# A change to a kernel

A Trainium2 kernel in raw Bass. Each change is traced through the code before it is run; then its result is given, and at the end why.

## The inputs

From the reference program:

~~~python
kernel_name = 'mk_vit_tower_cls_d2_tok_img768_r4_f15d80'
~~~

The reference program's inputs, by name, type and shape:

~~~text
x: float32 [16, 3, 96, 96]
cls_tok: float32 [1, 1, 192]
L0_tok_W: float32 [192, 768]
L0_tok_b: float32 [192]
L0_attn_qkv_w: float32 [576, 192]
L0_attn_qkv_b: float32 [576]
L0_attn_grassman_scale: float32 []
L0_attn_conv_w: float32 [12, 24]
L0_attn_conv_b: float32 [12]
L0_attn_proj_w: float32 [192, 192]
L0_attn_proj_b: float32 [192]
L0_ffn_W1_w: float32 [192, 576]
L0_ffn_W1_b: float32 [576]
L0_ffn_W2_w: float32 [192, 192]
L0_ffn_W2_b: float32 [192]
L0_ffn_r_w: float32 [192, 8]
L0_ffn_r_b: float32 [8]
L0_ffn_fc_w: float32 [8, 192, 768]
L0_ffn_fc_b: float32 [8, 768]
L0_ffn_proj_w: float32 [8, 768, 192]
L0_ffn_proj_b: float32 [8, 192]
L0_ffn_ln1_w: float32 [192]
L0_ffn_ln1_b: float32 [192]
L0_ffn_ln2_w: float32 [192]
L0_ffn_ln2_b: float32 [192]
L1_attn_w_qkv: float32 [576, 192]
L1_attn_w_proj: float32 [192, 192]
L1_attn_b_proj: float32 [192]
L1_ffn_w_router: float32 [192, 8]
L1_ffn_wi: float32 [8, 192, 768]
L1_ffn_wo: float32 [8, 768, 192]
~~~

## The kernel

This version passes the check below. Parts that the changes do not touch are left out, as marked.

~~~python
from contextlib import ExitStack
import numpy as np
import concourse.bass as bass
from concourse import mybir
F32 = mybir.dt.float32
U32 = mybir.dt.uint32
I32 = mybir.dt.int32
ALU = mybir.AluOpType
ACT = mybir.ActivationFunctionType
AX = mybir.AxisListType.X
IMAGES, TOKENS, DIM, HEADS, HD = 16, 37, 192, 12, 16
PATCHES = 36
T = IMAGES // 2
HALF = 64
KC = 2
C = DIM // KC
HC = HEADS // KC
PAIRS = HC // 2
COLS = T * TOKENS
ALLC = 2 * COLS
PK = 6
FF = 768
FC = FF // 128
EXPERTS = 8
NCH = 10
CH = 4
NP = NCH * CH
CAP = 23
SLOTS = T * CAP
QI = IMAGES // 4
QCOLS = QI * TOKENS
MATS = 2 * 2 * KC * T
R_QKVB = 0
R_PROJB = R_QKVB + 3 * DIM
R_W1B = R_PROJB + DIM
R_W2B = R_W1B + 2 * DIM
R_RB = R_W2B + DIM
R_BP = R_RB + EXPERTS
R_ALL = R_BP + DIM
Q_QKB = 0
Q_VB = Q_QKB + 4
Q_LN1W = Q_VB + 2
Q_LN1B = Q_LN1W + 2
Q_LN2W = Q_LN1B + 2
Q_LN2B = Q_LN2W + 2
Q_PB = Q_LN2B + 2
Q_FCB = Q_PB + 2 * EXPERTS
Q_GS = Q_FCB + FC * EXPERTS
Q_CB = Q_GS + 1
Q_CW = Q_CB + 1
Q_TB = Q_CW + 2 * HEADS
Q_CLS = Q_TB + KC
Q_ALL = Q_CLS + KC
K_ID = 0
K_TRI = K_ID + 128
K_VALID = K_TRI + 128
K_ONE = K_VALID + 128
K_II = K_ONE + 128
K_PAIR = K_II + 64
K_NEG = K_PAIR + 32
K_HEAD = K_NEG + 32
K_E1 = K_HEAD + HC
K_DN = K_E1 + 128
K_I8 = K_DN + NCH
K_I23 = K_I8 + EXPERTS
K_EYE = K_I23 + CAP
K_HALF = K_EYE + 256
K_CODE = K_HALF + 2
K_CODE3 = K_CODE + 4 * EXPERTS
K_MEANV = K_CODE3 + EXPERTS
K_MEANC = K_MEANV + 128
K_ALL = K_MEANC + 128
def vit_tower(nc, patches, tok_w, rows, cols, consts, qkv_w, proj_w, w1, w2, r_w, fc_w, pr_w,
              qkv2_w, proj2_w, router_w, wi, wo, scratch, out):
    ctx = ExitStack()
    with ctx:
        def sb(name, shape, dt=F32):
            return ctx.enter_context(nc.sbuf_tensor(name, shape, dt))
        def sem(name):
            return ctx.enter_context(nc.semaphore(name))
        def bc(ap, axis, n):
            v = ap.unsqueeze(axis)
            shape = list(v.shape)
            shape[axis] = n
            return v.broadcast_to(shape)
        PS = ctx.enter_context(nc.psum_tensor("PS", [128, 8, 512], F32))
        P = sb("P", [128, 2 * FC * ALLC])
        Q = sb("Q", [128, 8192])
        M = sb("M", [128, T * CH * 128])
        h = sb("h", [128, T, DIM])
        xn = sb("xn", [128, T, DIM])
        XT = sb("XT", [128, KC, T * 128])
# ... lines 93 to 95 left out
        col = sb("col", [128, Q_ALL])
        con = sb("con", [128, K_ALL])
        qkT = sb("qkT", [128, MATS, NP])
        qt = sb("qt", [128, MATS, NP])
# ... lines 100 to 108 left out
        routw = sb("routw", [128, KC, EXPERTS])
        wi_sb = sb("wi_sb", [128, 2, KC * FF])
        wo_sb = sb("wo_sb", [128, 2, FC * DIM])
        Lc = sb("Lc", [128, 15, 3, 16])
        Pf = sb("Pf", [128, 3 * 64])
# ... lines 114 to 116 left out
        def sm(*shape):
            n = int(np.prod(shape))
            v = small[:, at[0]:at[0] + n]
            at[0] += n
            if len(shape) == 1:
                return v
            names = "abcd"[:len(shape)]
            return v.rearrange(f"p ({' '.join(names)}) -> p {' '.join(names)}",
                               **{x: s for x, s in zip(names, shape)})
# ... lines 126 to 156 left out
        sc16 = sm(EXPERTS)
        ga = sm(EXPERTS)
        g8 = sm(8)
        gi_f = sm(8)
        gone = sm(8)
        gm = sm(EXPERTS)
        sq2 = sm(32)
        sk2 = sm(32)
        lmax = sm(T)
        fcb = sm(2, FC)
        gi = sb("gi", [128, 8], U32)
        Gd = sb("Gd", [16, EXPERTS, IMAGES])
        Gb = sb("Gb", [128, EXPERTS, IMAGES])
        quarters = sm(EXPERTS, 4)
        csum = sm(EXPERTS)
        cmax = sm(EXPERTS)
        several = sm(EXPERTS)
        used_codes = sb("used_codes", [1, 1], I32)
        pr = sb("pr", [128, T, EXPERTS])
        v8 = sb("v8", [128, T, 8])
        i8 = sb("i8", [128, T, 8], U32)
        i8f = sb("i8f", [128, T, 8])
        m12 = sb("m12", [128, 2, T, EXPERTS])
        rank = sb("rank", [128, 2, T, EXPERTS])
        gse = sb("gse", [128, T, EXPERTS])
        ytmp = qkT[:, :, :].rearrange("p m n -> p (m n)")[:, 0:4 * COLS].rearrange("p (i n) -> p i n", i=4)
        patT = P[:, 0:PK * IMAGES * PATCHES].rearrange("p (k n) -> p k n", k=PK)
        BD = P[:, 0:MATS * 32].rearrange("p (m c) -> p m c", m=MATS)
        S2 = P[:, 0:T * 8 * TOKENS].rearrange("p (t n) -> p t n", t=T)
        attnT = P[:, 2368:2368 + T * 512].rearrange("p (t n) -> p t n", t=T)
        BD2 = P[:, 0:32 * 32].rearrange("p (m c) -> p m c", m=32)
        oS = P[:, 3072:3072 + 32 * TOKENS].rearrange("p (m n) -> p m n", m=32)
        O = P[:, 4256:4256 + T * DIM].rearrange("p (t d) -> p t d", t=T)
        hT = [P[:, b * FC * ALLC:(b + 1) * FC * ALLC].rearrange("p (f n) -> p f n", f=FC) for b in range(2)]
        A = Q[:, 0:T * 2 * DIM].rearrange("p (t n) -> p t n", t=T)
        Gs = Q[:, 3072:5120].rearrange("p (m n) -> p m n", m=MATS)
        E = Q[:, 5120:6656].rearrange("p (a r c) -> p a r c", a=3, r=16)
# ... lines 194 to 203 left out
        GE = EXPERTS * CAP
        disp = Q[:, 0:T * GE].rearrange("p (g e c) -> p g e c", g=T, e=EXPERTS)
        comb = Q[:, T * GE:2 * T * GE].rearrange("p (g e c) -> p g e c", g=T, e=EXPERTS)
        xinT = Q[:, 2 * T * GE:4 * T * GE].rearrange("p (k e s) -> p k e s", k=KC, e=EXPERTS)
        combT = Q[:, 4 * T * GE:4 * T * GE + 2048].rearrange("p (g a n) -> p g a n", g=T, a=2)
        BLK = M[:, 0:16 * C].rearrange("p (j c) -> p j c", j=16)
        Mx = M[:, :].rearrange("p (t c a n) -> p t c a n", t=T, c=CH, a=2)
        yT = M[:, 0:2 * T * GE].rearrange("p (k g e c) -> p k g e c", k=KC, g=T, e=EXPERTS)
        hT1 = [P[:, b * FC * SLOTS:(b + 1) * FC * SLOTS].rearrange("p (f n) -> p f n", f=FC) for b in range(2)]
        yG = P[:, 2300:2300 + T * 2 * DIM].rearrange("p (g a n) -> p g a n", g=T, a=2)
        x1q = x1T[:, :, :].rearrange("p k (q n) -> p k q n", q=4)
        accq = acc[:, :, :].rearrange("p k (q n) -> p k q n", q=4)
        Gbq = Gb[:, :, :].rearrange("p e (q i) -> p e q i", q=4)
        fcball = col[:, Q_FCB:Q_FCB + FC * EXPERTS].rearrange("p (e f) -> p e f", f=FC)
        ident = con[:, K_ID:K_ID + 128]
        id96 = con[0:C, K_ID:K_ID + C]
        idpar = con[0:C, K_ID:K_ID + C].rearrange("p (a x) -> p a x", a=PAIRS)
        parity = [con[0:C, K_PAIR + HD * i:K_PAIR + HD * i + 1] for i in range(2)]
        head = [con[0:C, K_HEAD + i:K_HEAD + i + 1] for i in range(HC)]
        eye = con[:, K_EYE:K_EYE + 256].rearrange("p (r c) -> p r c", r=16)
        XTi = XT[0:C, :, :].rearrange("p k (t a n) -> p k t a n", a=2, n=HALF)
        def xt_round(r):
            return r if r < 2 else r + 1
        def xt_bank(e, b):
            return 4 + b if e in (0, 2) else b % 2
        def qk_bank(t):
            return 2 + t % 6
        def emb_in(kc, nh):
            return PS[0:C, 4 + 2 * nh + kc, 0:8 * PATCHES].rearrange("p (x n) -> p x n", n=PATCHES)
        def emb_out(kc, nh):
            return XT[0:C, kc, nh * 512:(nh + 1) * 512].rearrange("p (x n) -> p x n", n=HALF)[:, :, 1:TOKENS]
        def x1_in(b, kc):
            return PS[0:C, 4 + b, kc * 256:(kc + 1) * 256].rearrange("p (x n) -> p x n", n=HALF)[:, :, 0:TOKENS]
        def x1_out(b, kc):
            return x1T[0:C, kc, b * 148:(b + 1) * 148].rearrange("p (x n) -> p x n", n=TOKENS)
        def cq(i, p=C, n=1):
            return col[0:p, i:i + n]
        def qb_out(a, hd):
            return Qblk[0:C, a, :, :, :].rearrange("p m c x -> p (m c) x")[:, :, hd * NCH:(hd + 1) * NCH]
        def qb_in(a):
            return qt[0:C, a * 32:a * 32 + 16, :].rearrange("p m (c n) -> p (m c) n", c=CH)
        NALL = float(IMAGES * TOKENS * DIM)
        QK_BANKS = (0, 1, 4, 5, 2, 3, 6, 7)
        s_col, s_ident, s_const, s_row, s_attw, s_ffnw, s_l1w = [
            sem(n) for n in ("s_col", "s_ident", "s_const", "s_row", "s_attw", "s_ffnw", "s_l1w")]
        s_w = [sem("s_w0"), sem("s_w1")]
        s_v = [sem("s_v0"), sem("s_v1")]
        s_patk = [sem(f"s_patk{k}") for k in range(PK)]
        s_tokw = [sem(f"s_tokw{k}") for k in range(PK)]
        dchain, achain, pchain = sem("dchain"), sem("achain"), sem("pchain")
# ... lines 254 to 272 left out
        s_mixw, s_mixr, s_mix1 = sem("s_mixw"), sem("s_mixr"), sem("s_mix1")
        s_dots, s_s2, s_mixp, s_mixe = sem("s_dots"), sem("s_s2"), sem("s_mixp"), sem("s_mixe")
        s_sub, s_exp, s_att = sem("s_sub"), sem("s_exp"), sem("s_att")
        s_atp, s_atT = sem("s_atp"), sem("s_atT")
        s_av, s_oT = sem("s_av"), sem("s_oT")
        s_prj, s_h = sem("s_prj"), sem("s_h")
        s_w_ps, s_wsub, s_wexp, s_wT = sem("s_w_ps"), sem("s_wsub"), sem("s_wexp"), sem("s_wT")
        s_wv, s_os, s_scr2 = sem("s_wv"), sem("s_os"), sem("s_scr2")
        s_scr = [sem("s_scr0"), sem("s_scr1")]
        s_otp, s_ot = sem("s_otp"), sem("s_ot")
        s_zb = sem("s_zb")
        s_w2p, s_s = sem("s_w2p"), sem("s_s")
        s_gst, s_gps, s_gva, s_gsd, s_gsc = sem("s_gst"), sem("s_gps"), sem("s_gva"), sem("s_gsd"), sem("s_gsc")
        s_x1p, s_x1 = sem("s_x1p"), sem("s_x1")
        s_xbar, s_rps, s_nm, s_ge, s_gd, s_gbp, s_gb = [
            sem(n) for n in ("s_xbar", "s_rps", "s_nm", "s_ge", "s_gd", "s_gbp", "s_gb")]
        s_fcb, s_hp, s_gelu, s_yp, s_ytmp, s_acc, s_bst, s_edone = [
            sem(n) for n in ("s_fcb", "s_hp", "s_gelu", "s_yp", "s_ytmp", "s_acc", "s_bst", "s_edone")]
        s_used = sem("s_used")
        s_x2, s_x2p = sem("s_x2"), sem("s_x2p")
        s_q2, s_q2e, s_kv2, s_kv2e = sem("s_q2"), sem("s_q2e"), sem("s_kv2"), sem("s_kv2e")
        s_kvp, s_kvm, s_bd3, s_o2, s_o2e = sem("s_kvp"), sem("s_kvm"), sem("s_bd3"), sem("s_o2"), sem("s_o2e")
        s_lg, s_lsub, s_lexp, s_m12, s_rk = [sem(n) for n in ("s_lg", "s_lsub", "s_lexp", "s_m12", "s_rk")]
        s_disp, s_comb, s_xip, s_xin, s_ctp, s_ct = [
            sem(n) for n in ("s_disp", "s_comb", "s_xip", "s_xin", "s_ctp", "s_ct")]
        s_h1p, s_relu, s_y1p, s_y1 = sem("s_h1p"), sem("s_relu"), sem("s_y1p"), sem("s_y1")
        s_ygp, s_yg, s_fin, s_res, s_out = [sem(n) for n in ("s_ygp", "s_yg", "s_fin", "s_res", "s_out")]
        def code_of(codes, expert):
            return (codes >> (expert * 3)) & 7
        def quarter_of(codes, expert):
            return (code_of(codes, expert) - 1).with_bounds(min_val=0, max_val=3)
        block = ctx.enter_context(nc.Block())
        @block.sync
        def _(sp):
            for k in range(PK):
                sp.dma_start(tokw[:, k, :], tok_w[:, k, :]).then_inc(s_tokw[k], 16)
                sp.dma_start(patT[:, k, :], patches[:, k, :]).then_inc(s_patk[k], 16)
            sp.dma_start(col[:, :], cols[:, :]).then_inc(s_col, 16)
            sp.dma_start(con[:, 0:K_TRI], consts[:, 0:K_TRI]).then_inc(s_ident, 16)
            sp.dma_start(con[:, K_TRI:K_ALL], consts[:, K_TRI:K_ALL]).then_inc(s_const, 16)
            sp.dma_start(row[:, :], rows.partition_broadcast(128)).then_inc(s_row, 16)
            sp.dma_start(qkvw[0:C, :, :], qkv_w[:, :, :]).then_inc(s_attw, 16)
# ... lines 315 to 318 left out
            for b in range(2):
                sp.dma_start(wi_sb[0:C, b, :], fc_w[b, :, :]).then_inc(s_w[b], 16)
                sp.dma_start(wo_sb[:, b, :], pr_w[b, :, :]).then_inc(s_v[b], 16)
            sp.dma_start(qkv2w[0:C, :, :], qkv2_w[:, :, :]).then_inc(s_l1w, 16)
            sp.dma_start(proj2w[0:C, :, :], proj2_w[:, :, :]).then_inc(s_l1w, 16)
# ... lines 324 to 335 left out
            for b in range(2):
                sp.wait_ge(s_w[b], 16)
                sp.wait_ge(s_v[b], 16)
            sp.wait_ge(s_used, 1)
            codes = sp.value_load(used_codes[0:1, 0:1], min_val=0, max_val=8 ** EXPERTS - 1)
            with sp.Fori(1, EXPERTS // 2) as it:
                for b in range(2):
                    with sp.If(code_of(codes, it * 2 + b) != 0):
                        sp.wait_ge(s_yp, it * 8 + (4 * b - 4))
                        sp.dma_start(wi_sb[0:C, b, :], fc_w[it * 2 + b, :, :]).then_inc(s_w[b], 16)
                        sp.dma_start(wo_sb[:, b, :], pr_w[it * 2 + b, :, :]).then_inc(s_v[b], 16)
                    with sp.Else():
                        sp.wait_ge(s_yp, it * 8 + (4 * b - 4))
                        sp.sem_inc(s_w[b], 16)
                        sp.sem_inc(s_v[b], 16)
            for b in range(2):
                sp.wait_ge(s_yp, 4 * (EXPERTS + b - 1))
                sp.dma_start(wi_sb[0:C, b, :], wi[b, :, :]).then_inc(s_w[b], 16)
                sp.dma_start(wo_sb[:, b, :], wo[b, :, :]).then_inc(s_v[b], 16)
            with sp.Fori(1, EXPERTS // 2) as it:
                for b in range(2):
                    sp.wait_ge(s_edone, it * 2 + b)
                    sp.dma_start(wi_sb[0:C, b, :], wi[it * 2 + b, :, :]).then_inc(s_w[b], 16)
                    sp.dma_start(wo_sb[:, b, :], wo[it * 2 + b, :, :]).then_inc(s_v[b], 16)
            for t in range(T):
                sp.wait_ge(s_res, t + 1)
# ... lines 362 to 365 left out
        def _(po):
            n = [0]
            def link(ins):
                n[0] += 1
                ins.then_inc(pchain, 1)
                po.wait_ge(pchain, n[0])
# ... lines 372 to 392 left out
            F = E[:, :, :, 16:32]
# ... lines 394 to 411 left out
        def _(pe):
            def transposes(r, tiles=range(T)):
                for t in tiles:
                    pe.wait_ge(s_xn, r * T + t + 1)
                    if r >= 1 and t >= 4:
                        pe.wait_ge(s_xt, 4 * xt_round(r) + t // 2 - 1)
                    for kc in range(KC):
                        last = pe.transpose(PS[0:C, xt_bank(xt_round(r), t // 2),
                                               kc * 256 + (t % 2) * 128:kc * 256 + (t % 2) * 128 + 128],
                                            xn[:, t, kc * C:(kc + 1) * C], ident)
                    if t % 2:
                        last.then_inc(s_xtp, 1)
            def projection(ready, per_half, w):
                for t in range(T):
                    if t % 4 == 0:
                        pe.wait_ge(ready, per_half * (t // 4 + 1))
                    for kc in range(KC):
                        last = pe.matmul(PS[:, t, 0:DIM], XT[0:C, kc, t * 128:(t + 1) * 128], w[0:C, kc, :],
                                         start=(kc == 0), stop=(kc == 1))
                    last.then_inc(s_prj, 1)
# ... lines 432 to 456 left out
            pe.matmul(PS[:, 7, HEADS:HEADS + 1], con[0:HEADS, K_E1:K_E1 + 128], col[0:HEADS, Q_CB:Q_CB + 1],
                      start=True, stop=True).then_inc(s_mixr, 1)
            transposes(0, range(4))
            pe.wait_ge(s_attw, 32)
# ... lines 461 to 497 left out
            def top_rows(rows):
                for r in rows:
                    for par in range(2):
                        last = pe.matmul(PS[par * 64:par * 64 + 64, 4 + r // 8, (r % 8) * 48:(r % 8) * 48 + 48],
                                         qkT[0:C, :, r], idpar[:, :, par * 16:par * 16 + 16], start=True, stop=True)
                    if r % 8 == 7:
                        last.then_inc(s_et, 1)
# ... lines 505 to 535 left out
            for t in range(T + 1):
# ... lines 537 to 547 left out
                if t >= 1:
                    pe.wait_ge(s_s2, t)
                    pe.matmul(PS[:, (t - 1) % 4, 0:8 * TOKENS], mixT[:, :, :].rearrange("p k x -> p (k x)"),
                              S2[:, t - 1, :], start=True, stop=True).then_inc(s_mixp, 1)
            for t in range(T + 1):
                if t < T:
# ... lines 554 to 643 left out
            pe.wait_ge(s_gst, 1)
            pe.matmul(PS[:, 0, 0:2], con[:, K_MEANV:K_MEANV + 128], gst, start=True, stop=True).then_inc(s_gps, 1)
            pe.wait_ge(s_xbar, 1)
            for kc in range(KC):
# ... lines 648 to 651 left out
            pe.matmul(PS[0:C, 2, 0:128], con[0:IMAGES, K_ONE:K_ONE + C], Gd[:, :, :].rearrange("p e b -> p (e b)"),
                      start=True, stop=True).then_inc(s_gbp, 1)
            pe.wait_ge(s_gb, 1)
            pe.wait_ge(s_used, 1)
            codes = pe.value_load(used_codes[0:1, 0:1], min_val=0, max_val=8 ** EXPERTS - 1)
            with pe.Fori(0, EXPERTS // 2) as it:
                for b in range(2):
                    with pe.If(code_of(codes, it * 2 + b) > 4):
                        pe.wait_ge(s_w[b], it * 16 + 16)
                        for i in range(2 * FC):
# ... lines 662 to 668 left out
                            last.then_inc(s_hp, 1)
                        pe.wait_ge(s_v[b], it * 16 + 16)
                        pe.wait_ge(s_acc, it * 8 + (4 * b + 1))
                        for i in range(4):
# ... lines 673 to 681 left out
                    with pe.Else():
                        with pe.If(code_of(codes, it * 2 + b) != 0):
                            pe.wait_ge(s_w[b], it * 16 + 16)
                            quarter = quarter_of(codes, it * 2 + b)
                            for f in range(FC):
# ... lines 687 to 692 left out
                                last.then_inc(s_hp, 2)
                            pe.wait_ge(s_v[b], it * 16 + 16)
                            pe.wait_ge(s_acc, it * 8 + (4 * b + 1))
                            for kc in range(KC):
# ... lines 697 to 703 left out
                        with pe.Else():
                            pe.drain().then_inc(s_hp, 2 * FC)
                            pe.drain().then_inc(s_yp, 4)
            pe.sem_inc(s_edone, 1)
            pe.wait_ge(s_gst, 2)
            pe.matmul(PS[:, 0, 0:2], con[0:C, K_MEANC:K_MEANC + 128], gst[0:C], start=True, stop=True).then_inc(s_gps, 1)
            pe.wait_ge(s_x2, 2)
            for t in range(T):
# ... lines 712 to 715 left out
            def k_v(tiles):
                for t in tiles:
                    pe.wait_ge(s_xt, 12 + t // 2 + 1)
                    if t >= 6:
                        pe.wait_ge(s_kv2e, t - 5)
                    else:
                        pe.wait_ge(s_h, T + t + 3)
                    for kc in range(KC):
                        last = pe.matmul(PS[:, qk_bank(t), 0:2 * DIM], XT[0:C, kc, t * 128:(t + 1) * 128],
                                         qkv2w[0:C, kc, DIM:3 * DIM], start=(kc == 0), stop=(kc == 1))
                    last.then_inc(s_kv2, 1)
# ... lines 727 to 742 left out
            for t in range(T):
                pe.wait_ge(s_kv2e, t + 1)
                for kc in range(KC):
                    last = pe.matmul(PS[0:C, 4, (kc * 8 + t) * 2:(kc * 8 + t) * 2 + 2],
                                     Aabs[:, t, kc * C:(kc + 1) * C], con[:, K_HALF:K_HALF + 2], start=True, stop=True)
            last.then_inc(s_kvp, 1)
            pe.wait_ge(s_q2e, 2)
            for a in range(2):
                for kc in range(KC):
                    for t in range(T):
                        for j in range(PAIRS):
                            k0 = kc * C + 32 * j
                            last = pe.matmul(PS[32 * j:32 * j + 32, a, (kc * 8 + t) * 32:(kc * 8 + t) * 32 + 32],
                                             A[a * HALF:a * HALF + TOKENS, t, k0:k0 + 32],
                                             A[a * HALF:a * HALF + TOKENS, t, DIM + k0:DIM + k0 + 32],
                                             start=True, stop=True)
                last.then_inc(s_kvm, 1)
            pe.wait_ge(s_q2e, 4)
            for b in range(4):
                pe.wait_ge(s_bd3, b // 2 + 1)
                for i in range(8):
                    m = b * 8 + i
                    for p in range(PAIRS):
                        last = pe.matmul(PS[32 * p:32 * p + 32, 4 + b, i * TOKENS:(i + 1) * TOKENS],
                                         BD2[32 * p:32 * p + 32, m, :], qT2[32 * p:32 * p + 32, m, :], start=True, stop=True)
                last.then_inc(s_o2, 1)
            pe.wait_ge(s_o2e, 4)
            projection(s_o2e, 2, proj2w)
            transposes(3, range(4))
            for t in range(T):
                if t == 4:
                    transposes(3, range(4, T))
                if t == 0:
                    pe.wait_ge(s_h, 2 * T + 3)
                pe.wait_ge(s_xt, 16 + t // 2 + 1)
                for kc in range(KC):
                    last = pe.matmul(PS[:, 2, t * 8:t * 8 + 8], XT[0:C, kc, t * 128:(t + 1) * 128], routw[0:C, kc, :],
                                     start=(kc == 0), stop=(kc == 1))
            last.then_inc(s_lg, 1)
            pe.wait_ge(s_m12, 1)
            f1 = m12[:, 0].rearrange("p g e -> p (g e)")
            f2 = m12[:, 1].rearrange("p g e -> p (g e)")
            pe.matmul(PS[:, 5, 0:64], con[:, K_TRI:K_TRI + 128], f1, start=True, stop=True)
            pe.matmul(PS[:, 5, 64:128], con[:, K_ONE:K_ONE + 128], f1, start=True, stop=False)
            pe.matmul(PS[:, 5, 64:128], con[:, K_TRI:K_TRI + 128], f2, start=False, stop=True).then_inc(s_rk, 1)
            for g in range(T):
                pe.wait_ge(s_disp, g // 4 + 1)
                for kc in range(KC):
                    last = pe.matmul(PS[0:C, g, kc * GE:(kc + 1) * GE], xn[:, g, kc * C:(kc + 1) * C],
                                     disp[:, g].rearrange("p e c -> p (e c)"), start=True, stop=True)
                last.then_inc(s_xip, 1)
            pe.wait_ge(s_comb, 1)
            for b in range(4):
                pe.wait_ge(s_xin, b + 5)
                for i in range(4):
                    g, hf = 2 * b + i // 2, i % 2
                    src = comb[:, g].rearrange("p e c -> p (e c)")[:, hf * 92:(hf + 1) * 92]
                    last = pe.transpose(PS[0:92, 4 + b, i * 128:(i + 1) * 128], src, ident)
                last.then_inc(s_ctp, 1)
            pe.wait_ge(s_xin, 8)
            with pe.Fori(0, EXPERTS // 2) as it:
                for b in range(2):
                    pe.wait_ge(s_w[b], it * 16 + 80)
                    for i in range(3):
                        for u in range(2):
                            f = 2 * i + u
                            for kc in range(KC):
                                last = pe.matmul(PS[:, 3 * b + i, u * SLOTS:(u + 1) * SLOTS],
                                                 wi_sb[0:C, b, kc * FF + f * 128:kc * FF + (f + 1) * 128],
                                                 xinT[0:C, kc, it * 2 + b, :], start=(kc == 0), stop=(kc == 1))
                        last.then_inc(s_h1p, 1)
                    pe.wait_ge(s_v[b], it * 16 + 80)
                    pe.wait_ge(s_ct, 4)
                    pe.wait_ge(s_y1, it * 2 + (b + 1))
                    for kc in range(KC):
                        for f in range(FC):
                            if kc == 0 and f % 2 == 0:
                                pe.wait_ge(s_relu, it * 6 + (3 * b + f // 2 + 1))
                            last = pe.matmul(PS[0:C, 6 + b, kc * SLOTS:(kc + 1) * SLOTS],
                                             wo_sb[:, b, f * DIM + kc * C:f * DIM + (kc + 1) * C],
                                             hT1[b][:, f, :], start=(f == 0), stop=(f == FC - 1))
                    last.then_inc(s_edone, 1)
            pe.wait_ge(s_y1, EXPERTS + 2)
            for g in range(T):
                for hf in range(2):
                    for kc in range(KC):
                        src = yT[0:C, kc, g].rearrange("p e c -> p (e c)")[:, hf * 92:(hf + 1) * 92]
                        last = pe.matmul(PS[0:92, g, hf * DIM + kc * C:hf * DIM + (kc + 1) * C], src, id96,
                                         start=True, stop=True, is_transpose=True)
                last.then_inc(s_ygp, 1)
            for g in range(T):
                pe.wait_ge(s_yg, g + 1)
                for hf in range(2):
                    last = pe.matmul(PS[:, g, 0:DIM], combT[0:92, g, hf, :], yG[0:92, g, hf, :],
                                     start=(hf == 0), stop=(hf == 1))
                last.then_inc(s_fin, 1)
        @block.scalar
        def _(ac):
            n = [0]
            def link(ins):
                n[0] += 1
                ins.then_inc(achain, 1)
                ac.wait_ge(achain, n[0])
            def evac_xt(r, banks):
                for b in banks:
                    ac.wait_ge(s_xtp, r * 4 + b + 1)
                    ac.activation(XT[0:C, :, b * 256:(b + 1) * 256],
                                  PS[0:C, xt_bank(r, b), :].rearrange("p (k x) -> p k x", k=KC), ACT.Copy).then_inc(s_xt, 1)
            def sqrt_ln(r, hf):
                ac.wait_ge(s_var, 2 * r + hf + 1)
                ac.activation(sd[:, 4 * hf:4 * hf + 4], mv[:, 4 * hf:4 * hf + 4, 1], ACT.Sqrt, bias=eps).then_inc(s_sd, 1)
            preloads = [0]
            def preload(func):
                preloads[0] += 1
                ac.activation(dummies[:, preloads[0] - 1:preloads[0]], eps, func)
# ... lines 858 to 911 left out
            def mix_evac(t):
                ac.wait_ge(s_mixp, t + 1)
                ac.activation(Mx[:, t, :, :, 0:TOKENS].rearrange("p c a n -> p (c a) n"),
                              PS[:, t % 4, 0:8 * TOKENS].rearrange("p (x n) -> p x n", n=TOKENS), ACT.Identity,
                              bias=convb).then_inc(s_mixe, 1)
            def exp_pair(u):
                ac.wait_ge(s_sub, u + 1)
                v = Mx[:, 2 * u:2 * u + 2, :, :, 0:TOKENS].rearrange("p t c a n -> p (t c a) n")
                ac.activation(v, v, ACT.Exp).then_inc(s_exp, 1)
# ... lines 921 to 977 left out
            with ac.Fori(0, EXPERTS // 2) as it:
                for b in range(2):
                    with ac.If(code_of(codes, it * 2 + b) > 4):
                        ac.activation(fcb[:, b, :], fcball[:, it * 2 + b, :], ACT.Copy).then_inc(s_fcb, 1)
                        ac.wait_ge(s_fcb, it * 2 + (b + 1))
                        for i in range(2 * FC):
                            f, nh = divmod(i, 2)
                            ac.wait_ge(s_hp, it * 24 + (b * 12 + i + 1))
                            ac.activation(hT[b][:, f, nh * COLS:(nh + 1) * COLS], PS[:, i % 4, 0:COLS],
                                          ACT.Gelu_apprx_tanh,
                                          bias=fcb[:, b, f:f + 1]).then_inc(s_gelu, 1)
                    with ac.Else():
                        with ac.If(code_of(codes, it * 2 + b) != 0):
                            ac.activation(fcb[:, b, :], fcball[:, it * 2 + b, :], ACT.Copy).then_inc(s_fcb, 1)
                            ac.wait_ge(s_fcb, it * 2 + (b + 1))
                            for f in range(FC):
                                ac.wait_ge(s_hp, it * 24 + (b * 12 + 2 * f + 2))
                                ac.activation(hT[b][:, f, 0:QCOLS], PS[:, f % 4, 0:QCOLS], ACT.Gelu_apprx_tanh,
                                              bias=fcb[:, b, f:f + 1]).then_inc(s_gelu, 2)
                        with ac.Else():
                            ac.drain().then_inc(s_gelu, 2 * FC)
                            ac.drain().then_inc(s_fcb, 1)
            preload(ACT.Sqrt)
# ... lines 1001 to 1008 left out
            def kv_out(tiles):
                for t in tiles:
                    ac.wait_ge(s_kv2, t + 1)
                    ac.activation(A[:, t, :], PS[:, qk_bank(t), 0:2 * DIM], ACT.Copy)
                    ac.activation(Aabs[:, t, :], PS[:, qk_bank(t), 0:DIM], ACT.Abs).then_inc(s_kv2e, 1)
# ... lines 1014 to 1018 left out
            for i in range(4):
                ac.wait_ge(s_q2, i + 1)
                ac.activation(qT2[0:C, i * 8:(i + 1) * 8, :], PS[0:C, 4 * (i // 2) + i % 2, 0:COLS].rearrange("p (t n) -> p t n", t=T),
                              ACT.Copy).then_inc(s_q2e, 1)
            kv_out(range(4, T))
            for i in range(4):
                a, kc = divmod(i, 2)
                ac.wait_ge(s_o2, i + 1)
                ac.activation(XTi[:, kc, :, a, 0:TOKENS], PS[0:C, 4 + i, 0:COLS].rearrange("p (t n) -> p t n", t=T),
                              ACT.Copy).then_inc(s_o2e, 1)
            for hf in range(2):
                sqrt_ln(3, hf)
                evac_xt(4, range(2 * hf, 2 * hf + 2))
            preload(ACT.Exp)
            ac.wait_ge(s_lsub, 1)
            ac.activation(pr[:, :, :], pr[:, :, :], ACT.Exp).then_inc(s_lexp, 1)
            for g in range(T):
                ac.wait_ge(s_xip, g + 1)
                ac.activation(xinT[0:C, :, :, g * CAP:(g + 1) * CAP],
                              PS[0:C, g, 0:KC * GE].rearrange("p (k e c) -> p k e c", k=KC, e=EXPERTS),
                              ACT.Copy).then_inc(s_xin, 1)
            for b in range(4):
                ac.wait_ge(s_ctp, b + 1)
                ac.activation(combT[0:92, 2 * b:2 * b + 2, :, :].rearrange("p g a n -> p (g a n)"), PS[0:92, 4 + b, :],
                              ACT.Copy).then_inc(s_ct, 1)
            with ac.Fori(0, EXPERTS // 2) as it:
                for b in range(2):
                    ac.wait_ge(s_edone, it * 2 + 1)
                    for i in range(3):
                        ac.wait_ge(s_h1p, it * 6 + (3 * b + i + 1))
                        ac.activation(hT1[b][:, 2 * i:2 * i + 2, :].rearrange("p f n -> p (f n)"),
                                      PS[:, 3 * b + i, 0:2 * SLOTS], ACT.Relu).then_inc(s_relu, 1)
            for g in range(T):
                ac.wait_ge(s_ygp, g + 1)
                ac.activation(yG[0:92, g, :, :].rearrange("p a n -> p (a n)"), PS[0:92, g, 0:2 * DIM],
                              ACT.Copy).then_inc(s_yg, 1)
        @block.vector
        def _(ve):
            n = [0]
            def link(ins):
                n[0] += 1
                ins.then_inc(dchain, 1)
                ve.wait_ge(dchain, n[0])
            def scale_tiles(r, hf):
                ts = range(4 * hf, 4 * hf + 4)
                for t in ts:
                    last = ve.bn_aggr(mv[:, t, :], stats[:, t, :])
                last.then_inc(s_var, 1)
                ve.wait_ge(s_sd, 2 * r + hf + 1)
                link(ve.reciprocal(rstd[:, 4 * hf:4 * hf + 4], sd[:, 4 * hf:4 * hf + 4]))
                for t in ts:
                    ve.tensor_scalar(xn[:, t, :], h[:, t, :], mv[:, t, 0:1], rstd[:, t:t + 1], ALU.subtract,
                                     ALU.mult).then_inc(s_xn, 1)
            def normalise_embedding(hf):
                for t in range(4 * hf, 4 * hf + 4):
                    ve.wait_ge(s_hcopy, t + 1)
                    last = ve.bn_stats(stats[:, t, :], h[:, t, :])
                link(last)
                scale_tiles(0, hf)
            def residual_norm(r, done, base):
                for hf in range(2):
                    for t in range(4 * hf, 4 * hf + 4):
                        ve.wait_ge(done, base + t + 1)
                        ve.tensor_tensor(h[:, t, :], PS[:, t, 0:DIM], h[:, t, :], ALU.add).then_inc(s_h, 1)
                        if t % 4:
                            ve.wait_ge(s_h, (r - 1) * T + t)
                            ve.bn_stats(stats[:, t - 1, :], h[:, t - 1, :])
                    ve.wait_ge(s_h, (r - 1) * T + 4 * hf + 4)
                    link(ve.bn_stats(stats[:, 4 * hf + 3, :], h[:, 4 * hf + 3, :]))
                    scale_tiles(r, hf)
            ve.wait_ge(s_col, 16)
            link(ve.tensor_tensor(wpT[0:HEADS, :], cq(Q_CW, HEADS, HEADS), cq(Q_CW + HEADS, HEADS, HEADS), ALU.add))
            ve.tensor_scalar(wpT[0:HEADS, :], wpT[0:HEADS, :], cq(Q_GS, HEADS), None, ALU.mult).then_inc(s_mixw, 1)
            for nh in range(2):
                ve.wait_ge(s_emb, 2 * nh + 2)
                ve.tensor_scalar(emb_out(1, nh), emb_in(1, nh), cq(Q_TB + 1, C), None, ALU.add).then_inc(s_ed, 1)
            normalise_embedding(0)
            ve.wait_ge(s_mixr, 1)
            ve.wait_ge(s_zero, 4)
            ve.tensor_copy(convb, PS[:, 7, HEADS:HEADS + 1])
            ve.tensor_tensor(mixT[:, :, 0:60].rearrange("p k (o n) -> p k o n", o=HC),
                             bc(PS[:, 7, 0:HEADS].rearrange("p (k o) -> p k o", k=KC), 3, NCH),
                             bc(bc(con[:, K_DN:K_DN + NCH], 1, HC), 1, KC), ALU.mult).then_inc(s_mix1, 2)
            normalise_embedding(1)
            ve.wait_ge(s_row, 16)
# ... lines 1104 to 1111 left out
            def mark(ins):
                n[0] += 1
                ins.then_inc(dchain, 1)
                return n[0]
# ... lines 1116 to 1277 left out
            ve.wait_ge(s_x1, 1)
            ve.tensor_reduce(xbar[0:C, :, 0:8], x1i[:, :, 0:8], AX, ALU.add).then_inc(s_xbar, 1)
            ve.tensor_copy(acc[0:C, :, :], x1T[0:C, :, :])
            ve.wait_ge(s_rps, 1)
            link(ve.scalar_tensor_tensor(sc16[0:IMAGES], PS[0:IMAGES, 1, 0:EXPERTS], 1.0 / TOKENS,
                                         row[0:IMAGES, R_RB:R_RB + EXPERTS], ALU.mult, ALU.add))
            link(ve.tensor_reduce(gone[0:IMAGES, 0:1], sc16[0:IMAGES], AX, ALU.max))
            ve.tensor_scalar(sc16[0:IMAGES], sc16[0:IMAGES], gone[0:IMAGES, 0:1], None, ALU.subtract).then_inc(s_nm, 1)
            ve.wait_ge(s_ge, 1)
            link(ve.tensor_reduce(gone[0:IMAGES, 1:2], ga[0:IMAGES], AX, ALU.add))
# ... lines 1288 to 1308 left out
            link(ve.tensor_reduce(gone[0:1, 3:4], cmax[0:1], AX, ALU.add))
            ve.tensor_copy(used_codes[0:1, 0:1], gone[0:1, 3:4]).then_inc(s_used, 1)
            ve.wait_ge(s_used, 1)
            codes = ve.value_load(used_codes[0:1, 0:1], min_val=0, max_val=8 ** EXPERTS - 1)
            ve.sem_inc(s_acc, 1)
            ve.sem_inc(s_bst, 1)
            with ve.Fori(0, EXPERTS // 2) as it:
                for b in range(2):
# ... lines 1317 to 1340 left out
                    with ve.Else():
                        with ve.If(code_of(codes, it * 2 + b) != 0):
# ... lines 1343 to 1357 left out
                            for i in range(4):
                                kc, nh = divmod(i, 2)
                                ve.bn_stats(stats[0:C, i, :], acc[0:C, kc, nh * COLS:(nh + 1) * COLS])\
                                  .then_inc(s_bst, 1)
                        with ve.Else():
                            ve.drain().then_inc(s_acc, 4)
                            ve.drain().then_inc(s_ytmp, 4)
# ... lines 1365 to 1369 left out
            ve.wait_ge(s_q2e, 4)
            link(ve.tensor_reduce(sq2[0:C], qT2[0:C], AX, ALU.add, apply_absolute_value=True))
            link(ve.tensor_scalar(sq2[0:C], sq2[0:C], 1e-12, None, ALU.max))
            ve.wait_ge(s_kvp, 1)
            link(ve.tensor_scalar(sk2[0:C].rearrange("p (a m) -> p m a", a=2),
                                  PS[0:C, 4, 0:32].rearrange("p (m a) -> p m a", a=2), 1e-12, None, ALU.max))
            link(ve.reciprocal(sq2[0:C], sq2[0:C]))
            link(ve.reciprocal(sk2[0:C], sk2[0:C]))
            link(ve.tensor_tensor(sk2[0:C], sk2[0:C], sq2[0:C], ALU.mult))
            link(ve.tensor_tensor(kvs[0:C], bc(con[0:C, K_PAIR:K_PAIR + 32], 1, 32), bc(sk2[0:C], 2, 32), ALU.mult))
            for a in range(2):
                ve.wait_ge(s_kvm, a + 1)
# ... lines 1382 to 1386 left out
            lg = PS[:, 2, 0:64].rearrange("p (g e) -> p g e", g=T)
            link(ve.tensor_reduce(lmax, lg, AX, ALU.max))
            ve.tensor_tensor(pr[:, :, :], lg, bc(lmax, 2, EXPERTS), ALU.subtract).then_inc(s_lsub, 1)
            ve.wait_ge(s_lexp, 1)
            link(ve.tensor_reduce(lmax, pr[:, :, :], AX, ALU.add))
            link(ve.reciprocal(lmax, lmax))
            link(ve.tensor_tensor(pr[:, :, :], pr[:, :, :], bc(lmax, 2, EXPERTS), ALU.mult))
            for g in range(T):
                last = ve.max(v8[:, g, :], pr[:, g, :])
            link(last)
            for g in range(T):
# ... lines 1398 to 1400 left out
            for k in range(2):
                last = ve.tensor_tensor(m12[:, k], bc(con[:, K_I8:K_I8 + 8], 1, T), bc(i8f[:, :, k], 2, EXPERTS),
                                        ALU.is_equal)
            link(last)
            mf = m12[:, :, :, :].rearrange("p k g e -> p (k g e)")
            ve.tensor_scalar(mf, mf, con[:, K_VALID:K_VALID + 1], None, ALU.mult).then_inc(s_m12, 1)
            ve.wait_ge(s_rk, 1)
            ve.wait_ge(s_m12, 1)
            link(ve.tensor_tensor(rank[:, :, :, :].rearrange("p k g e -> p (k g e)"), PS[:, 5, 0:128], mf, ALU.mult))
            link(ve.tensor_tensor(rank[:, 0], rank[:, 0], rank[:, 1], ALU.add))
            link(ve.tensor_scalar(rank[:, 0], rank[:, 0], -1.0, None, ALU.add))
            link(ve.tensor_tensor(gse[:, :, :], m12[:, 0], m12[:, 1], ALU.add))
            link(ve.tensor_tensor(gse[:, :, :], gse[:, :, :], pr[:, :, :], ALU.mult))
            GEf = T * EXPERTS
            rk = bc(rank[:, 0].rearrange("p g e -> p (g e)"), 2, CAP)
            dv = Q[:, 0:T * GE].rearrange("p (x c) -> p x c", c=CAP)
            cv = Q[:, T * GE:2 * T * GE].rearrange("p (x c) -> p x c", c=CAP)
            for hf in range(2):
                x = slice(hf * GEf // 2, (hf + 1) * GEf // 2)
                ve.tensor_tensor(dv[:, x], rk[:, x], bc(con[:, K_I23:K_I23 + CAP], 1, GEf // 2),
                                 ALU.is_equal).then_inc(s_disp, 1)
            ve.wait_ge(s_disp, 2)
            ve.tensor_tensor(cv, dv, bc(gse[:, :, :].rearrange("p g e -> p (g e)"), 2, CAP), ALU.mult)\
              .then_inc(s_comb, 1)
            ve.sem_inc(s_y1, 2)
            with ve.Fori(0, EXPERTS // 2) as it:
                for b in range(2):
                    ve.wait_ge(s_edone, it * 2 + (b + 2))
                    ve.tensor_copy(yT[0:C, :, :, it * 2 + b, :],
                                   PS[0:C, 6 + b, 0:KC * SLOTS].rearrange("p (k g c) -> p k g c", k=KC, g=T))\
                      .then_inc(s_y1, 1)
            for t in range(T):
                ve.wait_ge(s_fin, t + 1)
                ve.tensor_tensor(h[:, t, :], PS[:, t, 0:DIM], h[:, t, :], ALU.add).then_inc(s_res, 1)
def constants():
    k = np.zeros((128, K_ALL), np.float32)
    p = np.arange(128)
    k[:, K_ID:K_ID + 128] = np.eye(128)
    k[:, K_TRI:K_TRI + 128] = p[:, None] <= p[None, :]
    k[:, K_VALID:K_VALID + 128] = (p % HALF < TOKENS)[:, None]
    k[:, K_ONE:K_ONE + 128] = 1
    k[:, K_II:K_II + 64] = (p % 64)[:, None] == np.arange(64)
    same = ((p // HD) % 2)[:, None] == np.arange(32) // HD
    k[:, K_PAIR:K_PAIR + 32] = same
    k[:, K_NEG:K_NEG + 32] = np.where(same, 0.0, -1e30)
    k[:, K_HEAD:K_HEAD + HC] = (p // HD)[:, None] == np.arange(HC)
    for hd in range(HEADS):
        c0 = K_E1 + (hd // HC) * 64 + (hd % HC) * NCH
        k[hd, c0:c0 + NCH] = 1
    q = p % 64
    k[:, K_DN:K_DN + NCH] = ((q % NCH)[:, None] == np.arange(NCH)) & (q < HC * NCH)[:, None]
    k[:, K_I8:K_I8 + EXPERTS] = np.arange(EXPERTS)
    k[:, K_I23:K_I23 + CAP] = np.arange(CAP)
    k[:, K_EYE:K_EYE + 256] = np.eye(16).reshape(-1)
    for a in range(2):
        k[a * HALF:a * HALF + TOKENS, K_HALF + a] = 1
    place = 8 ** np.arange(EXPERTS)
    k[:, K_CODE:K_CODE + 4 * EXPERTS] = (place[:, None] * np.arange(1, 5)).reshape(-1)
    k[:, K_CODE3:K_CODE3 + EXPERTS] = 3 * place
    k[:, K_MEANV:K_MEANV + 128] = (p % HALF < TOKENS)[:, None] / (2 * TOKENS)
    k[:, K_MEANC:K_MEANC + 128] = 1 / C
    return k
def layout(i):
    def chunks(w, parts, size):
        return w.reshape(parts, size, -1).transpose(1, 0, 2)
    pat = i["x"].reshape(IMAGES, 3, 6, 16, 6, 16).transpose(3, 5, 1, 0, 2, 4).reshape(PK, 128, IMAGES * PATCHES)
    rows = np.concatenate([i["L0_attn_qkv_b"], i["L0_attn_proj_b"], i["L0_ffn_W1_b"][:2 * DIM], i["L0_ffn_W2_b"],
                           i["L0_ffn_r_b"], i["L1_attn_b_proj"]])
    cols = np.zeros((128, Q_ALL), np.float32)
    cols[:C, Q_QKB:Q_QKB + 4] = i["L0_attn_qkv_b"][:2 * DIM].reshape(4, C).T
    cols[:C, Q_VB:Q_VB + 2] = i["L0_ffn_W1_b"][2 * DIM:].reshape(2, C).T
    for at, name in ((Q_LN1W, "ln1_w"), (Q_LN1B, "ln1_b"), (Q_LN2W, "ln2_w"), (Q_LN2B, "ln2_b")):
        cols[:C, at:at + 2] = i["L0_ffn_" + name].reshape(2, C).T
    cols[:C, Q_PB:Q_PB + 16] = i["L0_ffn_proj_b"].reshape(2 * EXPERTS, C).T
    cols[:, Q_FCB:Q_FCB + 48] = i["L0_ffn_fc_b"].reshape(FC * EXPERTS, 128).T
    cols[:C, Q_TB:Q_TB + KC] = i["L0_tok_b"].reshape(KC, C).T
    cols[:C, Q_CLS:Q_CLS + KC] = i["cls_tok"].reshape(KC, C).T
    cols[:, Q_GS] = i["L0_attn_grassman_scale"]
    cols[:HEADS, Q_CB] = i["L0_attn_conv_b"]
    cols[:HEADS, Q_CW:Q_CW + 24] = i["L0_attn_conv_w"].reshape(HEADS, 2, HEADS).transpose(2, 1, 0).reshape(HEADS, 24)
    ew = lambda w: w.reshape(EXPERTS, KC, C, FF).transpose(0, 2, 1, 3).reshape(EXPERTS, C, KC * FF)
    eo = lambda w: w.reshape(EXPERTS, FC, 128, DIM).transpose(0, 2, 1, 3).reshape(EXPERTS, 128, FC * DIM)
    return {
        "patches": pat.transpose(1, 0, 2),
# ... lines 1485 to 1501 left out
def kernel(**inputs):
    import concourse.bacc as bacc
    from concourse.bass_utils import run_bass_kernel_spmd
    arrays = {f"in_{k}": np.ascontiguousarray(v) for k, v in layout({k: np.asarray(v) for k, v in inputs.items()}).items()}
    nc = bacc.Bacc("TRN2", target_bir_lowering=False, num_devices=1)
    args = [nc.dram_tensor(k, v.shape, mybir.dt.from_np(v.dtype), kind="ExternalInput").ap() for k, v in arrays.items()]
    scratch = nc.dram_tensor("scratch", (T, 2, KC, C, TOKENS), F32, kind="Internal").ap()
    out = nc.dram_tensor("out_0", (IMAGES, TOKENS, DIM), F32, kind="ExternalOutput").ap()
    vit_tower(nc, *args, scratch, out)
    return run_bass_kernel_spmd(nc, [arrays], core_ids=[0]).results[0]["out_0"]
~~~

## The check

Each version is built for the chip and then run in the instruction-level simulator with its race detector on. The run must end, and the outputs must be finite and agree with the reference within bounds. A version can fail by a data race, a semaphore race, a deadlock, NaN or inf, wrong values, a read of memory that it has not written, or a refusal by the build. The simulator fills memory that was never written with NaN and refuses most reads of bytes that still belong to an earlier tile.

## Change 1, to the kernel above

~~~diff
--- before.py
+++ after.py
@@ -27,6 +27,7 @@
 NP = NCH * CH
 CAP = 23
 SLOTS = T * CAP
+FILL = (16, 20)
 QI = IMAGES // 4
 QCOLS = QI * TOKENS
 MATS = 2 * 2 * KC * T
@@ -67,7 +68,8 @@
 K_HALF = K_EYE + 256
 K_CODE = K_HALF + 2
 K_CODE3 = K_CODE + 4 * EXPERTS
-K_MEANV = K_CODE3 + EXPERTS
+K_POW4 = K_CODE3 + EXPERTS
+K_MEANV = K_POW4 + EXPERTS
 K_MEANC = K_MEANV + 128
 K_ALL = K_MEANC + 128
 def vit_tower(nc, patches, tok_w, rows, cols, consts, qkv_w, proj_w, w1, w2, r_w, fc_w, pr_w,
@@ -172,6 +174,8 @@
         cmax = sm(EXPERTS)
         several = sm(EXPERTS)
         used_codes = sb("used_codes", [1, 1], I32)
+        filled = sm(3, EXPERTS)
+        fill_codes = sb("fill_codes", [1, 1], I32)
         pr = sb("pr", [128, T, EXPERTS])
         v8 = sb("v8", [128, T, 8])
         i8 = sb("i8", [128, T, 8], U32)
@@ -288,6 +292,7 @@
             sem(n) for n in ("s_xbar", "s_rps", "s_nm", "s_ge", "s_gd", "s_gbp", "s_gb")]
         s_fcb, s_hp, s_gelu, s_yp, s_ytmp, s_acc, s_bst, s_edone = [
             sem(n) for n in ("s_fcb", "s_hp", "s_gelu", "s_yp", "s_ytmp", "s_acc", "s_bst", "s_edone")]
+        s_filled = sem("s_filled")
         s_used = sem("s_used")
         s_x2, s_x2p = sem("s_x2"), sem("s_x2p")
         s_q2, s_q2e, s_kv2, s_kv2e = sem("s_q2"), sem("s_q2e"), sem("s_kv2"), sem("s_kv2e")
@@ -785,6 +790,8 @@
             pe.matmul(PS[:, 5, 0:64], con[:, K_TRI:K_TRI + 128], f1, start=True, stop=True)
             pe.matmul(PS[:, 5, 64:128], con[:, K_ONE:K_ONE + 128], f1, start=True, stop=False)
             pe.matmul(PS[:, 5, 64:128], con[:, K_TRI:K_TRI + 128], f2, start=False, stop=True).then_inc(s_rk, 1)
+            pe.matmul(PS[:, 5, 128:192], con[:, K_ONE:K_ONE + 128], f1, start=True, stop=False)
+            pe.matmul(PS[:, 5, 128:192], con[:, K_ONE:K_ONE + 128], f2, start=False, stop=True).then_inc(s_rk, 1)
             for g in range(T):
                 pe.wait_ge(s_disp, g // 4 + 1)
                 for kc in range(KC):
@@ -800,28 +807,39 @@
                     last = pe.transpose(PS[0:92, 4 + b, i * 128:(i + 1) * 128], src, ident)
                 last.then_inc(s_ctp, 1)
             pe.wait_ge(s_xin, 8)
+            pe.wait_ge(s_filled, 1)
+            fills = pe.value_load(fill_codes[0:1, 0:1], min_val=0, max_val=4 ** EXPERTS - 1)
+            def expert(it, b, n):
+                for i in range(3):
+                    for u in range(2):
+                        f = 2 * i + u
+                        for kc in range(KC):
+                            last = pe.matmul(PS[:, 3 * b + i, u * SLOTS:u * SLOTS + n * T],
+                                             wi_sb[0:C, b, kc * FF + f * 128:kc * FF + (f + 1) * 128],
+                                             xinT[0:C, kc, it * 2 + b, 0:n * T], start=(kc == 0), stop=(kc == 1))
+                    last.then_inc(s_h1p, 1)
+                pe.wait_ge(s_v[b], it * 16 + 80)
+                pe.wait_ge(s_ct, 4)
+                pe.wait_ge(s_y1, it * 2 + (b + 1))
+                for kc in range(KC):
+                    for f in range(FC):
+                        if kc == 0 and f % 2 == 0:
+                            pe.wait_ge(s_relu, it * 6 + (3 * b + f // 2 + 1))
+                        last = pe.matmul(PS[0:C, 6 + b, kc * SLOTS:kc * SLOTS + n * T],
+                                         wo_sb[:, b, f * DIM + kc * C:f * DIM + (kc + 1) * C],
+                                         hT1[b][:, f, 0:n * T], start=(f == 0), stop=(f == FC - 1))
+                last.then_inc(s_edone, 1)
             with pe.Fori(0, EXPERTS // 2) as it:
                 for b in range(2):
                     pe.wait_ge(s_w[b], it * 16 + 80)
-                    for i in range(3):
-                        for u in range(2):
-                            f = 2 * i + u
-                            for kc in range(KC):
-                                last = pe.matmul(PS[:, 3 * b + i, u * SLOTS:(u + 1) * SLOTS],
-                                                 wi_sb[0:C, b, kc * FF + f * 128:kc * FF + (f + 1) * 128],
-                                                 xinT[0:C, kc, it * 2 + b, :], start=(kc == 0), stop=(kc == 1))
-                        last.then_inc(s_h1p, 1)
-                    pe.wait_ge(s_v[b], it * 16 + 80)
-                    pe.wait_ge(s_ct, 4)
-                    pe.wait_ge(s_y1, it * 2 + (b + 1))
-                    for kc in range(KC):
-                        for f in range(FC):
-                            if kc == 0 and f % 2 == 0:
-                                pe.wait_ge(s_relu, it * 6 + (3 * b + f // 2 + 1))
-                            last = pe.matmul(PS[0:C, 6 + b, kc * SLOTS:(kc + 1) * SLOTS],
-                                             wo_sb[:, b, f * DIM + kc * C:f * DIM + (kc + 1) * C],
-                                             hT1[b][:, f, :], start=(f == 0), stop=(f == FC - 1))
-                    last.then_inc(s_edone, 1)
+                    fill = (fills >> ((it * 2 + b) * 2)) & 3
+                    with pe.If(fill > 1):
+                        expert(it, b, CAP)
+                    with pe.Else():
+                        with pe.If(fill > 0):
+                            expert(it, b, FILL[1])
+                        with pe.Else():
+                            expert(it, b, FILL[0])
             pe.wait_ge(s_y1, EXPERTS + 2)
             for g in range(T):
                 for hf in range(2):
@@ -1034,7 +1052,7 @@
             ac.activation(pr[:, :, :], pr[:, :, :], ACT.Exp).then_inc(s_lexp, 1)
             for g in range(T):
                 ac.wait_ge(s_xip, g + 1)
-                ac.activation(xinT[0:C, :, :, g * CAP:(g + 1) * CAP],
+                ac.activation(xinT[0:C, :, :, g:SLOTS:T],
                               PS[0:C, g, 0:KC * GE].rearrange("p (k e c) -> p k e c", k=KC, e=EXPERTS),
                               ACT.Copy).then_inc(s_xin, 1)
             for b in range(4):
@@ -1417,17 +1435,26 @@
             cv = Q[:, T * GE:2 * T * GE].rearrange("p (x c) -> p x c", c=CAP)
             for hf in range(2):
                 x = slice(hf * GEf // 2, (hf + 1) * GEf // 2)
+                if hf:
+                    ve.wait_ge(s_rk, 2)
+                    ve.tensor_reduce(filled[0:1, 0], PS[0:1, 5, 128:192].rearrange("p (g e) -> p e g", g=T), AX, ALU.max)
                 ve.tensor_tensor(dv[:, x], rk[:, x], bc(con[:, K_I23:K_I23 + CAP], 1, GEf // 2),
                                  ALU.is_equal).then_inc(s_disp, 1)
             ve.wait_ge(s_disp, 2)
             ve.tensor_tensor(cv, dv, bc(gse[:, :, :].rearrange("p g e -> p (g e)"), 2, CAP), ALU.mult)\
               .then_inc(s_comb, 1)
+            ve.tensor_scalar(filled[0:1, 1], filled[0:1, 0], float(FILL[0]), None, ALU.is_gt)
+            link(ve.tensor_scalar(filled[0:1, 2], filled[0:1, 0], float(FILL[1]), None, ALU.is_gt))
+            link(ve.tensor_tensor(filled[0:1, 1], filled[0:1, 1], filled[0:1, 2], ALU.add))
+            link(ve.tensor_tensor(filled[0:1, 1], filled[0:1, 1], con[0:1, K_POW4:K_POW4 + EXPERTS], ALU.mult))
+            link(ve.tensor_reduce(gone[0:1, 3:4], filled[0:1, 1], AX, ALU.add))
+            ve.tensor_copy(fill_codes[0:1, 0:1], gone[0:1, 3:4]).then_inc(s_filled, 1)
             ve.sem_inc(s_y1, 2)
             with ve.Fori(0, EXPERTS // 2) as it:
                 for b in range(2):
                     ve.wait_ge(s_edone, it * 2 + (b + 2))
                     ve.tensor_copy(yT[0:C, :, :, it * 2 + b, :],
-                                   PS[0:C, 6 + b, 0:KC * SLOTS].rearrange("p (k g c) -> p k g c", k=KC, g=T))\
+                                   PS[0:C, 6 + b, 0:KC * SLOTS].rearrange("p (k c g) -> p k g c", k=KC, g=T))\
                       .then_inc(s_y1, 1)
             for t in range(T):
                 ve.wait_ge(s_fin, t + 1)
@@ -1457,6 +1484,7 @@
     place = 8 ** np.arange(EXPERTS)
     k[:, K_CODE:K_CODE + 4 * EXPERTS] = (place[:, None] * np.arange(1, 5)).reshape(-1)
     k[:, K_CODE3:K_CODE3 + EXPERTS] = 3 * place
+    k[:, K_POW4:K_POW4 + EXPERTS] = 4 ** np.arange(EXPERTS)
     k[:, K_MEANV:K_MEANV + 128] = (p % HALF < TOKENS)[:, None] / (2 * TOKENS)
     k[:, K_MEANC:K_MEANC + 128] = 1 / C
     return k
~~~

### Trace

1. The hunks, in order.
- `FILL = (16, 20)`; `K_POW4`, 8 new columns of `con`, with K_MEANV and K_MEANC shifted by 8.
- `filled = sm(3, EXPERTS)`, 24 floats of `small`; `fill_codes`, one int32; semaphore `s_filled`.
- PE: two more matmuls into bank 5, columns 128:192, then a second increment of `s_rk`.
- PE: `value_load` of `fill_codes`, the helper `expert(it, b, n)`, and three branches with n = 23, 20 or 16.
- ScalarE: `xinT` is written at `g:SLOTS:T`, so slot order becomes c-major.
- VectorE: `wait_ge(s_rk, 2)`, a max of PS[0:1, 5, 128:192], a code chain, and a yT evacuation viewed as `(k c g)`.
- `constants()` fills K_POW4 with powers of 4.

2. Is the slot layout consistent? For g=0 the slice 0:184:8 gives 23 elements, for g=3 it starts at 3, and for g=7 it is 7:184:8, 23 elements ending at 183. Slot c of group g sits at 8c+g. The first n·T columns are then slots 0..n-1 of all groups: n=16 gives 128, n=20 gives 160, n=23 gives 184. The evacuation reads `(k c g)` and permutes it to k g c, which matches yT[k, g, e, c]. The layout closes.

3. Do skipped slots hold only unused tokens? `f1` and `f2` are masked choices. ONE·f1 + ONE·f2 is the count per (g, e). The largest rank is that count minus 1, so a count of at most 16 uses slots 0..15. Code 0 covers counts to 16, code 1 to 20, and code 2 anything above. The packing is sum(code·4^e), at most 2·21845 = 43690, exact in fp32, and PE extracts two bits. `fill > 1` selects CAP. Correct.

4. The skipped columns. ScalarE still reads `PS[:, 3 * b + i, 0:2 * SLOTS]`, and VectorE still reads `PS[0:C, 6 + b, 0:KC * SLOTS]`. With n=16, columns 128:184 and 312:368 hold older data. In banks 6 and 7, xip wrote `PS[0:C, g, 0:368]`, so partitions 0:96 are written and finite. The stale yT entries meet zero rows of combT, since comb is dv·gse and dv is zero there. That product is zero.

5. Banks 0 to 5 are read over all 128 partitions, and xip covers only 96. For banks 2 to 5, `k_v` wrote `PS[:, qk_bank(t), 0:2 * DIM]`, columns 0:384 over 128 partitions. For banks 0 and 1, the projection covers 0:192 and the mixing matmul covers 0:296 over its 128 output partitions. Columns 312:368 of partitions 96..127 in those two banks have no printed writer before this; blocks that could write them are left out. The resulting hT1 columns are never read by the second matmul, because it takes `hT1[b][:, f, 0:n * T]`. Whether that read meets unwritten bytes stays undecided.

6. Semaphore totals in the branches. Each branch posts three `s_h1p` and one `s_edone`, as the removed body did. The waits on `s_v`, `s_ct`, `s_y1` and `s_relu` move into the helper, and `s_w` stays outside. For it=0, b=0: w at 80, v at 80, y1 at 1, relu 1..3. For it=1, b=0: w at 96, y1 at 3, relu 7..9. For it=3, b=1: w at 128, y1 at 8, relu 22..24. Nothing is lost.

7. Can `s_filled` or `s_rk` deadlock? PE posts both `s_rk` increments before its first `s_disp` wait. VectorE waits for 2 before its second dv, which PE needs only from g=4. VectorE then posts `s_filled` without needing anything from the expert loop, and PE loads afterwards. No cycle.

8. The VectorE code chain. `filled[0:1, 0]` is written by the reduce ahead of the second dv, whose increment brings `s_disp` to 2. VectorE waits for that before the chain, and the Trainium skill's VectorE page calls its queue strict FIFO and says a semaphore removes the stale read. The first is_gt is followed by a linked is_gt, and the add comes after the link. Each later operand is linked, and the copy carries `s_filled`. The K_POW4 bytes arrive with the `con[:, K_TRI:K_ALL]` load. This chain is ordered.

9. Bank 5 around `s_rk`. PE runs three matmuls into columns 0:128, and the third posts `s_rk` = 1. PE then goes straight on, with no wait, to
`pe.matmul(PS[:, 5, 128:192], ... f1, start=True, stop=False)` and its partner.
VectorE has `ve.wait_ge(s_rk, 1)` and then
`link(ve.tensor_tensor(rank..., PS[:, 5, 0:128], mf, ALU.mult))`.
Is that read ordered with the two new writes? The wait for 2 stands much later, in the `hf` loop, after this read. PE waits for nothing from VectorE between the third and fifth matmuls. So the read and both writes are unordered.

10. Do disjoint columns save it? The Trainium skill's PSUM page says two engines on one bank and quadrant at once raise a collision, a TensorE write against a VectorE read included, even at disjoint columns. Here the bank is 5 and all four quadrants are used by both. Before the change PE next touched bank 5 at xip g=5, behind `s_disp` = 2, which VectorE posts after its read. The new matmuls start right when the read is released, so overlap is likely too.

11. Does `start=True` at 128:192 hurt the sums? It clears bits for the whole bank, but the 64:128 group has finished and the data stays. Values hold.

12. Later bank 5 use: xip g=5 waits `s_disp` = 2, posted by the dv op behind the filled reduce, so that read is done.

13. Space and remaining operands. `con` grows by 32 bytes per partition. The room in `small` is set on a left-out line. The reduce has one PSUM input, and the step-8 write into SBUF is legal.

14. Weighing: the unordered PE write against the VectorE read in bank 5 exists on every schedule. It comes earlier than the undecided stale read of banks 0 and 1. Arithmetic and counts otherwise hold. The forecast is a PSUM bank conflict between the rank multiply and the two count matmuls; the remaining doubt is whether disjoint columns of one bank are counted as a conflict.

Verdict before the run: it fails with a data race (chance of passing: 27 in 100).

### Result

The version failed with a data race.

~~~text
PsumBankConflict: PSUM bank conflict (core 0): DVE READ(PS) and the earlier PE WRITE(PS) both use PSUM bank 5, partitions 0-31, and nothing orders them: the earlier instruction is PE instruction #1716 and engine DVE is only synchronized with PE instructions through #1714.
Prior Instruction I-2581 :  PE Matmult out=[dt.float32@PS_set+2688:[[4096, 128], [1, 64]]] in=[dt.float32@m12_set+64:[[128, 128], [1, 64]], dt.float32@con_set+384:[[1377, 128], [1, 128]]] start_tensor_calc=False stop_tensor_calc=True tile_size=(128, 128) tile_position=(0, 0)  update:S[s_rk]++1
Current Instruction I-4992 : DVE TensorTensor wait:S[s_m12]>=1 out=[dt.float32@rank_set:[[128, 128], [1, 128]]] in=[dt.float32@PS_set+2560:[[4096, 128], [1, 128]], dt.float32@m12_set:[[128, 128], [1, 128]]] op=AluOpType.mult  update:S[dchain]++1
~~~

## Trying a fix

Steps 9 and 10 found this fault. PE #1716, writing at 2688 = 5·512 + 128, is the fifth matmul; #1714 is the third, all that `ve.wait_ge(s_rk, 1)` covers. The repair makes that first VectorE wait count both `s_rk` increments.

~~~diff
--- before.py
+++ after.py
@@ -1423,5 +1423,5 @@
             mf = m12[:, :, :, :].rearrange("p k g e -> p (k g e)")
             ve.tensor_scalar(mf, mf, con[:, K_VALID:K_VALID + 1], None, ALU.mult).then_inc(s_m12, 1)
-            ve.wait_ge(s_rk, 1)
+            ve.wait_ge(s_rk, 2)
             ve.wait_ge(s_m12, 1)
             link(ve.tensor_tensor(rank[:, :, :, :].rearrange("p k g e -> p (k g e)"), PS[:, 5, 0:128], mf, ALU.mult))
~~~

The first VectorE read of bank 5 now follows the fifth matmul, and PE needs nothing from VectorE before it, so no deadlock arises. The later wait for 2 is already met. PE's next write there, at g = 5, stays behind `s_disp` = 2. The main risk is the read of columns 312:368, partitions 96 to 127, of banks 0 and 1, whose earlier writers are not all printed. Chance of passing: 76 in 100.

The patched version passed the check.

The passing run confirms that counting both `s_rk` increments closes the conflict; the patched version was not run on a chip. The forecast's "PE needs nothing from VectorE before it" is false: PE first passes `pe.wait_ge(s_m12, 1)`, which VectorE posts before its `s_rk` wait, so no cycle forms. The whole change stays; given up is overlap of the count matmuls with the rank multiply. They could instead follow PE's wait for `s_disp` = 1.

## Why change 1 failed

The rule comes from the Trainium skill's PSUM page: two engines may not use one bank and quadrant at once, even at disjoint columns, so a semaphore has to order them.

In the passing kernel PE next wrote bank 5 at `g` = 5 of the `s_xip` loop, behind `s_disp` = 2, posted after the multiply.

A chip would be harmed too if the accesses overlap, which the code allows: the page reports a collision error, status 1004, and wrong data for colliding readers.

The trace in hindsight. Step 9 decided it, and step 10 gave the rule on disjoint columns, which step 14 still left in doubt; the message confirms both.

Step 8 is false in its source: "VectorE page calls its queue strict FIFO". That statement stands in the PSUM and TensorE pages; the order the step drew still holds.

Step 5 left the read of columns 312:368 in banks 0 and 1, partitions 96..127, undecided because blocks are left out. The patched version has the same lines, and its run raised nothing there; which fill branches that run took is not shown. Step 13 left the room in `small` open on a left-out line; the failing version reached the race check, so it built.

To carry over. When matmuls are appended behind a semaphore increment into a PSUM bank whose earlier columns another engine reads on that increment, check the order by bank and quadrant, because disjoint columns do not separate the accesses.
